# Spreading the top-2 expert choice over a step's other Vector work, and moving the last batch's gate exponential and rank matmul into the start of the expert phase

A Trainium2 kernel in raw Bass, reviewed for correctness before it was run.

## The reference

~~~python
import numpy as np
import jax
import jax.numpy as jnp
def _softmax(x, axis=-1):
    return jax.nn.softmax(x, axis=axis)
def _gelu(x):
    return jax.nn.gelu(x, approximate=True)
def _silu(x):
    return jax.nn.silu(x)
def _sigmoid(x):
    return jax.nn.sigmoid(x)
def _layernorm(x, axis=-1, eps=1e-05):
    m = jnp.mean(x, axis=axis, keepdims=True)
    v = jnp.var(x, axis=axis, keepdims=True)
    return (x - m) / jnp.sqrt(v + eps)
def _scatter_add(tgt, idx, src, axis=0):
    return tgt.at[idx].add(src)
def _segment_sum(src, seg, n):
    return jax.ops.segment_sum(src, seg, n)
kernel_name = 'mk_seq_preln_d1_jaxref_r8_7d34bc'
def setup_inputs(seed: int=0):
    np.random.seed(seed)
    _w = jnp.asarray
    def _L0_attn_setup():
        import jax, jax.numpy as jnp
        import numpy as np
        key = jax.random.key(seed)
        k1, k2, k3 = jax.random.split(key, 3)
        N, S, D = (8, 256, 128)
        x = jax.random.normal(k1, (N, S, D), dtype=jnp.float32)
        std = np.sqrt(2.0 / D).astype(np.float32)
        w_lhs = jax.random.normal(k2, (1, 1, D), dtype=jnp.float32) * std
        w_rhs = jax.random.normal(k3, (1, 1, D), dtype=jnp.float32) * std
        return {'x': x, 'w_lhs': w_lhs, 'w_rhs': w_rhs}
    _L0_attn_in = _L0_attn_setup()
    def _L0_ffn_setup():
        import math
        import jax, jax.numpy as jnp
        import numpy as np
        TOP_K = 2
        _GELU_C = math.sqrt(2.0 / math.pi)
        def gelu_new(x):
            return 0.5 * x * (1.0 + jnp.tanh(_GELU_C * (x + 0.044715 * x * x * x)))
        key = jax.random.key(seed)
        ks = jax.random.split(key, 6)
        B, T, C, E, H = (2, 256, 128, 8, 512)
        s_in = 1.0 / math.sqrt(C)
        s_hid = 1.0 / math.sqrt(H)
        return {'x': jax.random.normal(ks[0], (B, T, C), dtype=jnp.float32), 'router_w': jax.random.normal(ks[1], (E, C), dtype=jnp.float32) * s_in, 'w_fc': jax.random.normal(ks[2], (E, C, H), dtype=jnp.float32) * s_in, 'b_fc': jax.random.normal(ks[3], (E, H), dtype=jnp.float32) * 0.02, 'w_proj': jax.random.normal(ks[4], (E, H, C), dtype=jnp.float32) * s_hid, 'b_proj': jax.random.normal(ks[5], (E, C), dtype=jnp.float32) * 0.02}
    _L0_ffn_in = _L0_ffn_setup()
    _d = {'L0_attn_x': _L0_attn_in['x'], 'L0_attn_w_lhs': _L0_attn_in['w_lhs'], 'L0_attn_w_rhs': _L0_attn_in['w_rhs'], 'L0_ffn_router_w': _L0_ffn_in['router_w'], 'L0_ffn_w_fc': _L0_ffn_in['w_fc'], 'L0_ffn_b_fc': _L0_ffn_in['b_fc'], 'L0_ffn_w_proj': _L0_ffn_in['w_proj'], 'L0_ffn_b_proj': _L0_ffn_in['b_proj']}
    _x0 = _d['L0_attn_x']
    _d['L0_attn_x'] = jax.random.normal(jax.random.fold_in(jax.random.key(seed), 1), (4, 1024, 128), dtype=_x0.dtype)
    del _x0
    return _d
def reference(L0_attn_x, L0_attn_w_lhs, L0_attn_w_rhs, L0_ffn_router_w, L0_ffn_w_fc, L0_ffn_b_fc, L0_ffn_w_proj, L0_ffn_b_proj):
    def _L0_attn_ref(x, w_lhs, w_rhs):
        import jax, jax.numpy as jnp
        import numpy as np
        lhs = x * w_lhs
        rhs = x * w_rhs
        scores = jnp.einsum('nsd,ntd->nst', lhs, rhs)
        attn = jax.nn.softmax(scores, axis=2)
        return jnp.einsum('nst,ntd->nsd', attn, x)
    def _L0_ffn_ref(x, router_w, w_fc, b_fc, w_proj, b_proj):
        import math
        import jax, jax.numpy as jnp
        import numpy as np
        TOP_K = 2
        _GELU_C = math.sqrt(2.0 / math.pi)
        def gelu_new(x):
            return 0.5 * x * (1.0 + jnp.tanh(_GELU_C * (x + 0.044715 * x * x * x)))
        B, T, C = x.shape
        E = router_w.shape[0]
        N = B * T
        xf = x.reshape(N, C)
        logits = xf @ router_w.T
        probs = jax.nn.softmax(logits, axis=-1)
        topk_probs, topk_idx = jax.lax.top_k(probs, TOP_K)
        topk_probs = topk_probs / jnp.sum(topk_probs, axis=-1, keepdims=True)
        combine = jnp.zeros((N, E), dtype=x.dtype).at[jnp.arange(N)[:, None], topk_idx].add(topk_probs)
        h = gelu_new(jnp.einsum('nc,ech->neh', xf, w_fc) + b_fc)
        out = jnp.einsum('neh,ehc->nec', h, w_proj) + b_proj
        y = jnp.einsum('nec,ne->nc', out, combine)
        return y.reshape(B, T, C)
    x = L0_attn_x
    x = x + _L0_attn_ref(_layernorm(x, axis=-1), L0_attn_w_lhs, L0_attn_w_rhs)
    x = x + _L0_ffn_ref(_layernorm(x, axis=-1), L0_ffn_router_w, L0_ffn_w_fc, L0_ffn_b_fc, L0_ffn_w_proj, L0_ffn_b_proj)
    return x
_drawn_inputs = setup_inputs
def setup_inputs(seed=0):
    import zlib
    import numpy as np
    out = dict(_drawn_inputs(seed))
    spreads = {}
    factors = {'L0_ffn_b_fc': 6.116, 'L0_ffn_b_proj': 4.093}
    for name, (base, spread) in spreads.items():
        noise = np.random.default_rng([zlib.crc32(name.encode()), seed]).standard_normal(out[name].shape)
        drawn = base * np.exp(spread * noise) if base else spread * noise
        out[name] = jnp.asarray(drawn.astype(out[name].dtype))
    for name, factor in factors.items():
        out[name] = (out[name] * factor).astype(out[name].dtype)
    return out
~~~

## The kernel before

This version passed the check below.

Parts that the change does not touch are left out, as marked.

~~~python
from contextlib import ExitStack
import concourse.bass as bass
from concourse import mybir
P = 128
F32 = mybir.dt.float32
F32R = mybir.dt.float32r
F16 = mybir.dt.float16
U32 = mybir.dt.uint32
I32 = mybir.dt.int32
ALU = mybir.AluOpType
ACT = mybir.ActivationFunctionType
AX_X = mybir.AxisListType.X
RMAX = bass.bass_isa.ReduceOp.max
EPS = 1e-5
TOP = 2.0 ** 14
def preln_attention_moe(nc, x, w_lhs, w_rhs, router_wT, w_fc, b_fc, w_proj, b_proj, out):
    NT = x.shape[1]
    D = x.shape[2]
    E = router_wT.shape[1]
    HID = w_fc.shape[2]
    HC = HID // P
    B = 4
    BT = NT // B
    S = BT * P
    N = NT * P
    K = 2
    ROW = D + 2
    H = 2
    W = H * P
    NB = 8
    NTILES = -(-((K * N + E * (W - 1)) // W) // NB) * NB
    EARLY = ((K * (N - S) - E * (W - 1)) // W) // NB * NB
    assert EARLY == 2 * NB
    NH = 4
    slots = nc.dram_tensor("slots", [E * N, ROW], F32, kind="Internal").ap()
    SPARE = K * N + E * W
    results = nc.dram_tensor("results", [SPARE + NTILES * W, D], F32, kind="Internal").ap()
    assert D == P and NT % (B * 8) == 0 and E == 8
    with ExitStack() as ctx:
        def sb(name, shape, dt):
            return ctx.enter_context(nc.sbuf_tensor(name, shape, dt))
        def sem(name):
            return ctx.enter_context(nc.semaphore(name))
# ... lines 44 to 87 left out
        scale_up = sb("scale_up", [P, 3], F32)
        scale_down = sb("scale_down", [P, 4], F32)
        logits = sb("logits", [P, NT, E], F32)
        best = sb("best", [P, BT, 2], F32)
        lg = sb("lg", [P, BT, E], F32)
        first_id = sb("first_id", [P, BT], F32)
        expert_id = sb("expert_id", [P, BT, E], F32)
        gap = sb("gap", [P, BT], F32)
        gate2 = sb("gate2", [P, BT], F32)
# ... lines 97 to 112 left out
        region = sb("region", [P, E], F32)
        count = sb("count", [P, E], F32)
        tiles_i = sb("tiles_i", [P, E], I32)
        tiles = sb("tiles", [P, E], F32)
        ends = [sb(f"ends{i}", [P, E], F32) for i in range(4)]
        last_row = sb("last_row", [P, E], F32)
        tile_id = sb("tile_id", [P, NTILES], F32)
        past = sb("past", [P, NTILES, E], F32)
        first = sb("first", [P, E], F32)
        used = sb("used", [P, E], F32)
        offset = sb("offset", [P, E], F32)
        expert_row = sb("expert_row", [P, NTILES, E], F32)
        of_expert = sb("of_expert", [P, NTILES], F32)
        tile_row = sb("tile_row", [P, NTILES], F32)
        tile_last = sb("tile_last", [P, NTILES], F32)
        digit = sb("digit", [P, NB], F32)
        digits = sb("digits", [P, NTILES // NB, NB], F32)
        turn_number = sb("turn_number", [P, NTILES // NB], F32)
        turn_experts = sb("turn_experts", [P, NTILES // NB], I32)
        tile_start = sb("tile_start", [P, NTILES], I32)
        skipped = sb("skipped", [P, NTILES], F32)
        place = sb("place", [P, H], F32)
        spare = sb("spare", [P, NTILES, H], F32)
        spare_row = sb("spare_row", [P, NTILES, H], F32)
        xs_all = raw_proj[:, 0:NB * H * ROW].rearrange("p (a h r) -> p a h r", a=NB, h=H)
        xs = [xs_all[:, a, :, :] for a in range(NB)]
        xT = sb("xT", [P, NH, 2 * W], F16)
        hid = raw_fc[:, :].rearrange("p (a c n) -> p a c n", a=NH, c=HC)
        hid_hi = h_parts[:, 0:NT // 2, :].rearrange("p t d -> p (t d)").rearrange("p (a c n) -> p a c n", a=NH, c=HC)
        hid_lo = h_parts[:, NT // 2:NT, :].rearrange("p t d -> p (t d)").rearrange("p (a c n) -> p a c n", a=NH, c=HC)
        biased = wide[:, :].rearrange("p (a h d) -> p a h d", a=NH, h=H)
# ... lines 144 to 146 left out
        bank = [ctx.enter_context(nc.psum_tensor(f"bank{i}", [P, 512], F32)) for i in range(2)]
        sc_ps = ctx.enter_context(nc.psum_tensor("sc_ps", [P, 4, 512], F32))
        av_ps = ctx.enter_context(nc.psum_tensor("av_ps", [P, 2, 512], F32))
# ... lines 150 to 176 left out
        ranks_made = sem("ranks_made")
        ranks_kept = sem("ranks_kept")
        qhi_made = sem("qhi_made")
        qlo_made = sem("qlo_made")
# ... lines 181 to 202 left out
        routed = sem("routed")
        logits_out = sem("logits_out")
        gap_made = sem("gap_made")
        waited_apart = sem("waited_apart")
        peak_made = sem("peak_made")
        peaks_made = sem("peaks_made")
        dve_chain = sem("dve_chain")
        route_chain = sem("route_chain")
        gate_exp = sem("gate_exp")
        w_split = sem("w_split")
# ... lines 213 to 238 left out
        N_CONSTS = 17
        block = ctx.enter_context(nc.Block())
        LAG = BT + 4
# ... lines 242 to 251 left out
        PIECES = BT
# ... lines 253 to 345 left out
        DIGIT = E.bit_length() - 1
# ... lines 347 to 369 left out
        def _(sp):
# ... lines 371 to 386 left out
            def load(k, a):
                start = sp.value_load(tile_start[0:1, bass.ds(k, 1)], min_val=0, max_val=E * N - W)
                if later(k, NB):
                    sp.wait_ge(returned[a], 16 * H * (k // NB))
                sp.dma_start(xs[a], slots[bass.ds(start, W), :].rearrange("(p h) r -> p h r", h=H)).then_inc(xs_in[a], 16)
            run_tiles(sp, no_experts, load, 0, 0, all_dispatched)
            for a in range(NB):
# ... lines 394 to 403 left out
        def _(pool):
# ... lines 405 to 418 left out
            for a in range(NB):
                ins = pool.memset(digit[:, a:a + 1], float(E ** a))
            ins.then_inc(consts, 1)
            pool.iota(place[:, :], pattern=[[1, H]], base=0, channel_multiplier=H,
                      allow_small_or_imprecise_dtypes=True).then_inc(consts, 1)
# ... lines 424 to 508 left out
            def step(k, a):
                if isinstance(k, int) and k < BT:
                    dispatch(NT - BT + k, a % 2)
                if later(k, 3):
# ... lines 513 to 515 left out
        def _(act):
            for b in range(B):
                at = bass.ds(b * BT, BT)
                cols = bass.ds(b * S, S)
                act.wait_ge(h_made, (b + 1) * BT)
                act.activation(h_parts[:, at, 0:D], h_tile[:, b % 2, :, :], ACT.Copy).then_inc(hhi_made, 1)
# ... lines 522 to 526 left out
            def make_q(v, a):
                if later(v, 2):
                    act.wait_ge(scored, v - 1)
                    act.wait_ge(qlo_made, v - 1)
                cols = bass.ds(v * P, P)
                act.activation(q_hi[:, a, :], hT[:, cols], ACT.Copy, scale=w_d[:, 2:3]).then_inc(qhi_made, 1)
            def make_prob(v, a):
                act.wait_ge(max_made, v + 1)
                if isinstance(v, int) and v < 2:
                    act.wait_ge(hlo_made, B)
                    act.wait_ge(h_turned, B)
# ... lines 538 to 540 left out
                act.activation(prob[:, a, :], scores[a], ACT.Exp, bias=neg_max[:, a:a + 1],
                               accum_out=row_sum[:, bass.ds(v, 1)]).then_inc(prob_made, 1)
            def make_prob_hi(v, a):
                act.activation(prob_hi[:, a, :], scores[a], ACT.Exp, bias=neg_max[:, a:a + 1]).then_inc(phi_made, 1)
            def step(u, a, j, b):
# ... lines 546 to 556 left out
                for i in pieces_at(u):
                    split_high(i)
                    split_high_proj(i)
                if later(u, BT) and j == 3:
                    gate_exps(b - 1)
            def split_high(i):
                raw, hi, lo, k = piece(i)
# ... lines 564 to 566 left out
            def split_high_proj(i):
                raw, hi, lo, k = piece(PIECES + i)
                act.wait_ge(wpr_scaled, i + 1)
                act.activation(hi, raw, ACT.Copy).then_inc(wprhi_made, 1)
            def gate_exps(b):
                act.wait_ge(gap_made, b + 1)
                act.activation(gate2[:, :], gap[:, :], ACT.Exp).then_inc(gate_exp, 1)
            def copy_h2T(v, a):
                act.wait_ge(h2_turned, v + 1)
                if later(v, 2):
                    act.wait_ge(routed, v - 1)
                act.activation(h2_parts[:, v, 0:D], h2[:, a, :], ACT.Copy).then_inc(h2hi_made, 1)
                act.activation(h2T[:, a, :], av_ps[:, a, 2 * D:3 * D], ACT.Copy).then_inc(h2T_made, 1)
            make_q(0, 0)
            make_q(1, 1)
            make_prob(0, 0)
            make_prob_hi(0, 0)
            make_q(2, 0)
            make_prob(1, 1)
            make_prob_hi(1, 1)
            make_q(3, 1)
            run_steps(act, step)
            copy_h2T(NT - 2, 0)
            copy_h2T(NT - 1, 1)
            gate_exps(B - 1)
            act.wait_ge(small_in, 48)
            expert = {}
            def copy_xT(k, a):
                act.wait_ge(xs_turned, k + 1)
                if later(k, NH):
                    act.wait_ge(fc_done, 2 * (k - NH + 1))
                act.activation(xT[:, a % NH, :], bank[a % 2][:, :].bitcast(F16)[:, 0:2 * W], ACT.Copy).then_inc(xT_made, 1)
            def gelu(k, a):
                e = expert[a]
                if later(k, NH):
                    act.wait_ge(hid_split, k - NH + 1)
                for c in range(HC):
                    if c % 2 == 0:
                        act.wait_ge(fc_done, k * 2 + c // 2 + 1)
                    act.activation(hid[:, a % NH, c, :], up_ps(a, c), ACT.Gelu_apprx_tanh,
                                   bias=bfc[:, e, c:c + 1], scale=scale_down[:, 0:1]).then_inc(gelu_done, 1)
            def gate(k, a):
                act.wait_ge(biased_made, k + 1)
                if later(k, NB):
                    act.wait_ge(returned[a], 16 * H * (k // NB))
                for h in range(H):
                    ins = act.activation(gated[a][h], biased[:, a % NH, h, :], ACT.Copy, scale=xs[a][:, h, D + 1:D + 2])
                ins.then_inc(gated_made, 1)
            def step(k, a):
                if tile_there(k + 1):
                    copy_xT(k + 1, (a + 1) % NB)
                if tile_there(k):
                    gelu(k, a)
                if later(k, 3):
                    gate(k - 3, (a - 3) % NB)
            act.wait_ge(table_made, 1)
            copy_xT(0, 0)
            run_tiles(act, expert_loader(act, expert), step, 3, 1, lambda: act.wait_ge(table_made, 2))
        @block.tensor
        def _(pe):
            pe.wait_ge(consts, N_CONSTS)
            for b in range(B):
                if b >= 2:
                    pe.wait_ge(hT_made, b - 1)
                for t in range(BT):
                    pe.wait_ge(h_made, b * BT + t + 1)
                    mm = pe.transpose(scores[b % 2][:, t * P:(t + 1) * P], h_tile[:, b % 2, t, :], ident[:, :])
                mm.then_inc(h_turned, 1)
            pe.wait_ge(hT_made, B)
            def score(v, a):
                pe.wait_ge(qhi_made, v + 1)
                pe.wait_ge(qlo_made, v + 1)
                if later(v, 2):
                    pe.wait_ge(phi_made, v - 1)
                first = (v // BT) * S
                for n in range(S // 512):
                    cols = bass.ds(first + n * 512, 512)
                    o = scores[a][:, n * 512:(n + 1) * 512]
                    pe.matmul(o, q_hi[:, a, :], hT_hi[:, cols], start=True, stop=False)
# ... lines 646 to 657 left out
            def attend(v, a):
                pe.wait_ge(pThi_made, v + 1)
                pe.wait_ge(pTlo_made, v + 1)
                if later(v, 2):
                    pe.wait_ge(att_made, v - 1)
                    pe.wait_ge(logits_out, v - 1)
                first = (v // BT) * BT
                for t in range(BT):
# ... lines 666 to 670 left out
            def step(u, a, j, b):
# ... lines 672 to 675 left out
                if later(u, 3):
                    route(u - 3, 1 - a)
                if later(u, BT) and j == 3:
                    pe.wait_ge(att_made, u - 1)
                    rank_batch(b - 1)
                turn(u, a)
                if later(u):
                    attend(u - 1, 1 - a)
                if later(u, BT) and j == 3:
                    pe.wait_ge(ranks_kept, b)
                if later(u, 2):
                    turn_h2(u - 2, a)
            def rank_batch(b):
                pe.wait_ge(taken_made, b + 1)
                pe.matmul(rank_ps[:, :], before[:, :], taken[:, :, :].rearrange("p t e -> p (t e)"), start=True, stop=False,
# ... lines 691 to 699 left out
            def route(v, a):
                pe.wait_ge(h2T_made, v + 1)
                pe.matmul(av_ps[:, a, 3 * D:3 * D + E], h2T[:, a, :], rwT[:, :], start=True, stop=True).then_inc(routed, 1)
            pe.wait_ge(hlo_made, B)
            pe.wait_ge(hTlo_made, 1)
            pe.wait_ge(small_in, 48)
            score(0, 0)
            score(1, 1)
            run_steps(pe, step)
            route(NT - 3, 1)
            attend(NT - 1, 1)
            turn_h2(NT - 2, 0)
            route(NT - 2, 0)
            turn_h2(NT - 1, 1)
            route(NT - 1, 1)
            rank_batch(B - 1)
            expert = {}
            def turn_slots(k, a):
                pe.wait_ge(xs_in[a], 16 * (k // NB + 1))
                if later(k, 2):
                    pe.wait_ge(xT_made, k - 1)
                o = bank[a % 2][:, :].bitcast(F16)
                for part in range(2):
                    for h in range(H):
                        x = xs[a][:, h, :].bitcast(F16)[:, part * D:(part + 1) * D]
                        mm = pe.transpose(o[:, part * W + h * P:part * W + (h + 1) * P], x, ident16[:, :])
                mm.then_inc(xs_turned, 1)
            def up(k, a):
                e = expert[a]
                pe.wait_ge(xT_made, k + 1)
                for c in range(HC):
                    if c % 2 == 0 and later(k, 2):
                        pe.wait_ge(gelu_done, (k - 2) * HC + c + 2)
                    o = up_ps(a, c)
                    w = slice(c * P, (c + 1) * P)
                    pe.matmul(o, wfc_hi[:, e, w], xT[:, a % NH, 0:W], start=True, stop=False, skip_group_check=True)
                    pe.matmul(o, wfc_hi[:, e, w], xT[:, a % NH, W:2 * W], start=False, stop=False, skip_group_check=True)
                    mm = pe.matmul(o, wfc_lo[:, e, w], xT[:, a % NH, 0:W], start=False, stop=True, skip_group_check=True)
                    if c % 2:
                        mm.then_inc(fc_done, 1)
            def down(k, a, of):
                e = of
                pe.wait_ge(hid_split, k + 1)
                if later(k, 2):
                    pe.wait_ge(biased_made, k - 1)
                for h in range(H):
                    s = slice(h * P, (h + 1) * P)
                    o = av_ps[:, a % 2, h * 2 * D:(h + 1) * 2 * D]
                    for c in range(HC):
                        pe.matmul(o, hid_hi[:, a % NH, c, s], wpr[:, e, c, :], start=(c == 0), stop=False, skip_group_check=True)
                        mm = pe.matmul(o[:, 0:D], hid_lo[:, a % NH, c, s], wpr[:, e, c, 0:D], start=False, stop=(c == HC - 1), skip_group_check=True)
                mm.then_inc(proj_done, 1)
            def step(k, a):
                if tile_there(k + 1):
                    turn_slots(k + 1, (a + 1) % NB)
                if tile_there(k):
                    up(k, a)
                if later(k, 2):
                    down(k - 2, (a - 2) % NB, expert[a - 2])
            pe.wait_ge(w_split, PIECES)
            pe.wait_ge(wpr_split, PIECES)
            pe.wait_ge(table_made, 1)
            turn_slots(0, 0)
            run_tiles(pe, expert_loader(pe, expert), step, 2, 1, lambda: pe.wait_ge(table_made, 2))
        @block.vector
        def _(dve):
            dve.wait_ge(w_in, 32)
            dve.tensor_tensor(w_d[:, 2:3], w_d[:, 0:1], w_d[:, 1:2], ALU.mult).then_inc(w_made, 1)
            def take_stats(b):
                dve.wait_ge(x_in[b], 16)
                if b >= 2:
                    dve.wait_ge(h_made, (b - 1) * BT)
                for t in range(BT):
                    ins = dve.bn_stats(stats[:, b % 2, t, :], res[:, b * BT + t, :])
                ins.then_inc(stats_made, 1)
                dve.wait_ge(stats_made, b + 1)
                for t in range(BT):
                    ins = dve.bn_aggr(moments[:, b % 2, t, :], stats[:, b % 2, t, :])
                ins.then_inc(moments_made, 1)
                dve.wait_ge(moments_made, b + 1)
                dve.tensor_scalar(var_eps[:, b % 2, :], moments[:, b % 2, :, 1], EPS, None, ALU.add).then_inc(var_made, 1)
            def normalise(b):
                dve.wait_ge(rstd_made, b + 1)
# ... lines 783 to 786 left out
                for t in range(BT):
                    dve.tensor_scalar(h_tile[:, b % 2, t, :], res[:, b * BT + t, :], moments[:, b % 2, t, 0:1],
                                      rstd[:, b % 2, t:t + 1], ALU.subtract, ALU.mult).then_inc(h_made, 1)
            def low_part(b):
                cols = bass.ds(b * S, S)
                dve.wait_ge(hT_made, b + 1)
                dve.tensor_tensor(hT_lo[:, cols], hT[:, cols], hT_hi[:, cols].bitcast(F32), ALU.subtract).then_inc(hTlo_made, 1)
# ... lines 794 to 802 left out
            chain = [0]
            def link(ins):
                chain[0] += 1
                ins.then_inc(dve_chain, 1)
                dve.wait_ge(dve_chain, chain[0])
            def find_peaks(i):
# ... lines 809 to 812 left out
                if i == PIECES:
                    dve.wait_ge(wpr_in, 16)
                dve.tensor_reduce(piece_peak[:, k, i % PIECES:i % PIECES + 1], flat, AX_X, ALU.max,
                                  apply_absolute_value=True).then_inc(piece_peaks, 1)
            def join_peaks():
                dve.wait_ge(piece_peaks, 2 * PIECES)
                dve.tensor_reduce(peak[:, 0:2], piece_peak[:, :, :], AX_X, ALU.max).then_inc(peak_made, 1)
                dve.wait_ge(small_in, 48)
                dve.tensor_reduce(peak[:, 2:3], bfc[:, :, :].rearrange("p e c -> p (e c)"), AX_X, ALU.max,
                                  apply_absolute_value=True).then_inc(peak_made, 1)
            def find_scales():
                dve.wait_ge(peaks_made, 1)
                link(dve.scalar_tensor_tensor(out=peaks[:, 2:3], in0=peaks[:, 0:1], scalar=float(D) ** 0.5 * D * 1.01,
                                              in1=peaks[:, 2:3], op0=ALU.mult, op1=ALU.add))
                link(dve.tensor_scalar(peaks[:, 0:3], peaks[:, 0:3], 2.0 ** -90, 2.0 ** 100, ALU.max, ALU.min))
                link(dve.tensor_scalar(pow2[:, :].bitcast(U32), peaks[:, 0:3].bitcast(U32), 0x7F800000, None, ALU.bitwise_and))
                link(dve.reciprocal(scale_up[:, :], pow2[:, :]))
                link(dve.tensor_scalar(scale_up[:, :], scale_up[:, :], TOP, None, ALU.mult))
                dve.sem_inc(scales_made, 1)
                link(dve.tensor_scalar(scale_down[:, 0:3], pow2[:, :], 1.0 / TOP, None, ALU.mult))
                link(dve.tensor_tensor(scale_down[:, 3:4], scale_down[:, 1:2], scale_down[:, 2:3], ALU.mult))
            def scale_proj(i):
                raw, hi, lo, k = piece(PIECES + i)
                dve.tensor_scalar(raw, raw, scale_up[:, k:k + 1], None, ALU.mult).then_inc(wpr_scaled, 1)
            def split_low(i):
                raw, hi, lo, k = piece(i)
                dve.wait_ge(whi_made, i + 1)
                dve.scalar_tensor_tensor(out=lo, in0=raw, scalar=scale_up[:, k:k + 1], in1=hi,
                                         op0=ALU.mult, op1=ALU.subtract).then_inc(w_split, 1)
            def split_q(v, a):
                dve.wait_ge(qhi_made, v + 1)
                dve.scalar_tensor_tensor(out=q_lo[:, a, :], in0=hT[:, bass.ds(v * P, P)], scalar=w_d[:, 2:3],
                                         in1=q_hi[:, a, :].bitcast(F32), op0=ALU.mult, op1=ALU.subtract).then_inc(qlo_made, 1)
            def split_h2(v, a):
                dve.wait_ge(h2hi_made, v + 1)
                dve.tensor_tensor(h2_parts[:, v, D:2 * D], h2[:, a, :], h2_parts[:, v, 0:D], ALU.subtract).then_inc(h2lo_made, 1)
            def row_max(v, a):
                dve.wait_ge(scored, v + 1)
                if later(v, 2):
                    dve.wait_ge(phi_made, v - 1)
                dve.tensor_reduce(neg_max[:, a:a + 1], scores[a], AX_X, ALU.max, negate=True).then_inc(max_made, 1)
            def invert(v, a):
                dve.wait_ge(prob_made, v + 1)
                dve.reciprocal(inv_sum[:, a:a + 1], row_sum[:, bass.ds(v, 1)]).then_inc(inv_made, 1)
            def add_attention(v, a):
                dve.wait_ge(inv_made, v + 1)
                dve.wait_ge(attended, v + 1)
                dve.scalar_tensor_tensor(out=att[:, a, :], in0=av_ps[:, a, 0:D], scalar=inv_sum[:, a:a + 1],
                                         in1=res[:, v, :], op0=ALU.mult, op1=ALU.add).then_inc(res_made, 1)
            def add_attention_low(v, a):
                dve.wait_ge(res_made, v + 1)
                dve.scalar_tensor_tensor(out=res[:, v, :], in0=av_ps[:, a, D:2 * D], scalar=inv_sum[:, a:a + 1],
                                         in1=att[:, a, :], op0=ALU.mult, op1=ALU.add).then_inc(att_made, 1)
            def take_stats2(v, a):
                wait_apart(dve, att_made, v + 1)
# ... lines 868 to 871 left out
            def take_var2(v, a):
                dve.wait_ge(ln2_moments, v + 1)
                dve.tensor_scalar(var2[:, a, :], moments2[:, a, 1:2], EPS, None, ALU.add).then_inc(ln2_var, 1)
            def make_h2(v, a):
                dve.wait_ge(ln2_rstd, v + 1)
                if later(v, 2):
                    dve.wait_ge(h2lo_made, v - 1)
                    dve.wait_ge(h2_turned, v - 1)
                dve.tensor_scalar(h2[:, a, :], res[:, v, :], moments2[:, a, 0:1], rstd2[:, a, :],
                                  ALU.subtract, ALU.mult).then_inc(h2_made, 1)
            def keep_logits(v, a):
                dve.wait_ge(routed, v + 1)
                dve.tensor_copy(logits[:, v, :], av_ps[:, a, 3 * D:3 * D + E]).then_inc(logits_out, 1)
            def bc(ap):
                return ap.unsqueeze(2).to_broadcast([P, BT, E])
            LINKS = 16
            done = [0]
            def route_link(b, ins):
                done[0] += 1
                ins.then_inc(route_chain, 1)
                dve.wait_ge(route_chain, b * LINKS + done[0])
            def best_expert(b, k):
                p = pick[k]
                if k == 0:
                    done[0] = 0
                    route_link(b, dve.tensor_copy(lg[:, :, :], logits[:, bass.ds(b * BT, BT), :]))
                route_link(b, dve.tensor_reduce(best[:, :, k], lg[:, :, :], AX_X, ALU.max))
                route_link(b, dve.tensor_tensor(p[:, :, :], lg[:, :, :], bc(best[:, :, k]), ALU.is_equal))
                route_link(b, dve.scalar_tensor_tensor(out=p[:, :, :], in0=p[:, :, :], scalar=-2.0 * E, in1=expert_id[:, :, :],
                                                       op0=ALU.mult, op1=ALU.add))
                route_link(b, dve.tensor_reduce(first_id[:, :], p[:, :, :], AX_X, ALU.min))
                route_link(b, dve.tensor_tensor(p[:, :, :], p[:, :, :], bc(first_id[:, :]), ALU.is_equal))
                if k == 0:
                    route_link(b, dve.scalar_tensor_tensor(out=lg[:, :, :], in0=p[:, :, :], scalar=-3e38, in1=lg[:, :, :],
                                                           op0=ALU.mult, op1=ALU.add))
                else:
                    dve.tensor_tensor(gap[:, :], best[:, :, 1], best[:, :, 0], ALU.subtract).then_inc(gap_made, 1)
                    dve.tensor_tensor(taken[:, 0:BT, :], pick[0][:, :, :], pick[1][:, :, :], ALU.add).then_inc(taken_made, 1)
            def keep_ranks(b):
                dve.wait_ge(ranked, b + 1)
                dve.tensor_tensor(rank[:, :, :], rank_ps[:, 0:BT * E].rearrange("p (t e) -> p t e", e=E),
                                  next_slot[:, :].unsqueeze(1).to_broadcast([P, BT, E]), ALU.add).then_inc(ranks_made, 1)
                dve.wait_ge(ranks_made, b + 1)
                dve.tensor_tensor(next_slot[:, :], next_slot[:, :], rank_ps[:, BT * E:(BT + 1) * E], ALU.add).then_inc(ranks_kept, 1)
            def find_slots(b):
                at = bass.ds(b * BT, BT)
                dve.wait_ge(gate_exp, b + 1)
                route_link(b, dve.tensor_scalar(gate_sum[:, :], gate2[:, :], 1.0, None, ALU.add))
                route_link(b, dve.reciprocal(gates[:, :, 0], gate_sum[:, :]))
                dve.tensor_tensor(gates[:, :, 1], gates[:, :, 0], gate2[:, :], ALU.mult).then_inc(slots_made, 1)
                for k in range(K):
                    route_link(b, dve.tensor_tensor(pick[k][:, :, :], pick[k][:, :, :], rank[:, :, :], ALU.mult))
                for k in range(K):
                    ins = dve.tensor_reduce(slot_f[:, :, k], pick[k][:, :, :], AX_X, ALU.add)
                ins.then_inc(slots_made, 1)
                dve.wait_ge(slots_made, 4 * b + 2)
                dve.tensor_copy(slot[:, at, :], slot_f[:, :, :]).then_inc(slots_made, 1)
                dve.tensor_copy(meta[:, at, :, 1], gates[:, :, :]).then_inc(slots_made, 1)
                if isinstance(b, int):
                    assert done[0] == LINKS, done[0]
                dve.wait_ge(slots_made, 4 * b + 4)
            def fill_stage(n, a):
                dve.wait_ge(dispatched[a], 16 + 16 * K * (n // 2))
                dve.tensor_copy(stage[a][:, :, D:ROW], meta[:, n, :, :]).then_inc(stage_made, 1)
                dve.tensor_copy(stage_slot[a][:, :], slot[:, n, :]).then_inc(stage_made, 1)
                dve.tensor_copy(stage[a][:, :, :].bitcast(F16)[:, :, 0:2 * D],
                                h2_parts[:, n, :].unsqueeze(1).to_broadcast([P, K, 2 * D])).then_inc(stage_made, 1)
            def step(u, a, j, b):
                if later(u, 3):
                    keep_logits(u - 3, 1 - a)
                if there(u + 2):
                    row_max(u + 2, a)
                if later(u):
                    invert(u - 1, 1 - a)
                if there(u + 3):
                    split_q(u + 3, 1 - a)
                if later(u, LAG):
                    fill_stage(u - LAG, a)
                if later(u, 3):
                    split_h2(u - 3, 1 - a)
                if later(u, BT) and j == 3:
                    keep_ranks(b - 1)
                dve.wait_ge(lo_turned, u + 1)
                if later(u, 2):
                    dve.wait_ge(attended, u - 1)
                dve.tensor_copy(probT_lo[:, a, :].bitcast(F32), turn_lo.bitcast(F32)).then_inc(pTlo_made, 1)
                if later(u, 2):
                    make_h2(u - 2, a)
                if later(u):
                    add_attention(u - 1, 1 - a)
                    add_attention_low(u - 1, 1 - a)
                    take_stats2(u - 1, 1 - a)
                    take_moments2(u - 1, 1 - a)
                    take_var2(u - 1, 1 - a)
                if isinstance(u, int) and u == 0:
                    for i in range(11, 2 * PIECES):
                        find_peaks(i)
                    join_peaks()
                if isinstance(u, int) and u == 1:
                    find_scales()
                for i in pieces_at(u):
                    scale_proj(i)
                    split_low(i)
                if later(u, BT) and j == 2:
                    best_expert(b - 1, 0)
                if later(u, BT) and j == 2:
                    best_expert(b - 1, 1)
                if later(u, BT) and j == 3:
                    find_slots(b - 1)
            dve.wait_ge(consts, N_CONSTS)
            split_q(0, 0)
            split_q(1, 1)
            for i in range(5):
                find_peaks(i)
            row_max(0, 0)
            find_peaks(5)
            row_max(1, 1)
            split_q(2, 0)
            for i in range(6, 11):
                find_peaks(i)
            run_steps(dve, step)
            keep_logits(NT - 3, 1)
# ... lines 994 to 998 left out
            add_attention_low(NT - 1, 1)
            take_stats2(NT - 1, 1)
            take_moments2(NT - 1, 1)
            take_var2(NT - 1, 1)
            make_table(dve, link, True, (0,))
            split_h2(NT - 3, 1)
            make_h2(NT - 1, 1)
            keep_logits(NT - 2, 0)
            for n in range(NT - LAG + 2, NT - BT):
                fill_stage(n, n % 2)
            split_h2(NT - 2, 0)
            make_table(dve, link, True, (1,))
            keep_logits(NT - 1, 1)
            split_h2(NT - 1, 1)
            dve.wait_ge(logits_out, NT)
            best_expert(B - 1, 0)
            best_expert(B - 1, 1)
            keep_ranks(B - 1)
            find_slots(B - 1)
            make_table(dve, link, False, (0,))
            expert = {}
            def keep_rows(k, a):
                dve.wait_ge(xs_in[a], 16 * (k // NB + 1))
                if later(k, NB):
                    dve.wait_ge(returned[a], 16 * H * (k // NB))
                dve.tensor_tensor(result_row[a][:, :], xs[a][:, :, D], spare_row[:, k, :], ALU.max).then_inc(row_made, 1)
            def split_hidden(k, a):
                dve.wait_ge(gelu_done, (k + 1) * HC)
                if later(k, NH):
                    dve.wait_ge(proj_done, k - NH + 1)
                h = hid[:, a % NH, :, :].rearrange("p c n -> p (c n)")
                hi = hid_hi[:, a % NH, :, :].rearrange("p c n -> p (c n)")
                lo = hid_lo[:, a % NH, :, :].rearrange("p c n -> p (c n)")
                dve.tensor_scalar(hi, h, scale_up[:, 2:3], None, ALU.mult).then_inc(split_hi, 1)
                dve.wait_ge(split_hi, k + 1)
                dve.scalar_tensor_tensor(out=lo, in0=h, scalar=scale_up[:, 2:3], in1=hi,
                                         op0=ALU.mult, op1=ALU.subtract).then_inc(hid_split, 1)
            def add_bias(k, a, of):
                e = of
# ... lines 1038 to 1041 left out
                y = biased[:, a % NH, :, :]
                dve.scalar_tensor_tensor(out=y, in0=o[:, :, 0, :], scalar=scale_down[:, 3:4],
                                         in1=bpr[:, bass.ds(e, 1), :].to_broadcast([P, H, D]), op0=ALU.mult, op1=ALU.add).then_inc(bias_added, 1)
                dve.wait_ge(bias_added, k + 1)
                dve.scalar_tensor_tensor(out=y, in0=o[:, :, 1, :], scalar=scale_down[:, 3:4],
                                         in1=y, op0=ALU.mult, op1=ALU.add).then_inc(biased_made, 1)
            def step(k, a):
                if isinstance(k, int) and k < BT:
                    fill_stage(NT - BT + k, a % 2)
                if isinstance(k, int) and k == BT:
                    make_table(dve, link, False, (1,))
                if tile_there(k):
# ... lines 1054 to 1059 left out
            for b in range(B):
# ... lines 1061 to 1063 left out
                dve.wait_ge(results_in[b], 16)
                dve.tensor_tensor(r, r, both[:, :, 0, :], ALU.add).then_inc(summed, 1)
                dve.wait_ge(summed, b + 1)
                dve.tensor_tensor(r, r, both[:, :, 1, :], ALU.add).then_inc(added, 1)
_INS = ['L0_attn_x', 'L0_attn_w_lhs', 'L0_attn_w_rhs', 'L0_ffn_router_w', 'L0_ffn_w_fc', 'L0_ffn_b_fc',
        'L0_ffn_w_proj', 'L0_ffn_b_proj']
def kernel(**inputs):
# ... lines 1071 to 1089 left out
    for name, a in laid.items():
        a = _np.ascontiguousarray(a)
        arrays[f"in_{name}_dram"] = a
        args.append(nc.dram_tensor(f"in_{name}_dram", a.shape, _mybir.dt.from_np(a.dtype), kind="ExternalInput").ap())
    out = nc.dram_tensor("out_0_dram", laid["x"].shape, _mybir.dt.float32, kind="ExternalOutput").ap()
    preln_attention_moe(nc, *args, out)
    r = _run(nc, [arrays], core_ids=[0])
    got = r.results[0]["out_0_dram"]
    return _np.ascontiguousarray(got.transpose(1, 0, 2)).reshape(n_b, n_s, d)
~~~

## The change

The Vector engine's chain of small dependent routing operations stalls on its own latency, so the change cuts it into thirteen numbered pieces and places them between the other operations of the step in which a batch is routed. For the last batch, TensorE now begins the first expert tiles before the rank matmul, and ScalarE copies the first transposed tile before the gate exponential. A one-column Gelu right after that exponential brings in the Gelu table ahead of the first real use. A new wait in `down` protects the PSUM that the rank matmul still occupies.

~~~diff
--- before.py
+++ after.py
@@ -124,8 +124,9 @@
         expert_row = sb("expert_row", [P, NTILES, E], F32)
         of_expert = sb("of_expert", [P, NTILES], F32)
         tile_row = sb("tile_row", [P, NTILES], F32)
         tile_last = sb("tile_last", [P, NTILES], F32)
+        gelu_ready = sb("gelu_ready", [P, 1], F32)
         digit = sb("digit", [P, NB], F32)
         digits = sb("digits", [P, NTILES // NB, NB], F32)
         turn_number = sb("turn_number", [P, NTILES // NB], F32)
         turn_experts = sb("turn_experts", [P, NTILES // NB], I32)
@@ -587,9 +588,8 @@
             make_q(3, 1)
             run_steps(act, step)
             copy_h2T(NT - 2, 0)
             copy_h2T(NT - 1, 1)
-            gate_exps(B - 1)
             act.wait_ge(small_in, 48)
             expert = {}
             def copy_xT(k, a):
                 act.wait_ge(xs_turned, k + 1)
@@ -620,8 +620,10 @@
                 if later(k, 3):
                     gate(k - 3, (a - 3) % NB)
             act.wait_ge(table_made, 1)
             copy_xT(0, 0)
+            gate_exps(B - 1)
+            act.activation(gelu_ready[:, :], scale_down[:, 0:1], ACT.Gelu_apprx_tanh)
             run_tiles(act, expert_loader(act, expert), step, 3, 1, lambda: act.wait_ge(table_made, 2))
         @block.tensor
         def _(pe):
             pe.wait_ge(consts, N_CONSTS)
@@ -711,9 +713,8 @@
             turn_h2(NT - 2, 0)
             route(NT - 2, 0)
             turn_h2(NT - 1, 1)
             route(NT - 1, 1)
-            rank_batch(B - 1)
             expert = {}
             def turn_slots(k, a):
                 pe.wait_ge(xs_in[a], 16 * (k // NB + 1))
                 if later(k, 2):
@@ -739,8 +740,10 @@
                         mm.then_inc(fc_done, 1)
             def down(k, a, of):
                 e = of
                 pe.wait_ge(hid_split, k + 1)
+                if isinstance(k, int) and k < 2:
+                    pe.wait_ge(ranks_kept, B)
                 if later(k, 2):
                     pe.wait_ge(biased_made, k - 1)
                 for h in range(H):
                     s = slice(h * P, (h + 1) * P)
@@ -753,8 +756,10 @@
                 if tile_there(k + 1):
                     turn_slots(k + 1, (a + 1) % NB)
                 if tile_there(k):
                     up(k, a)
+                if isinstance(k, int) and k == 0:
+                    rank_batch(B - 1)
                 if later(k, 2):
                     down(k - 2, (a - 2) % NB, expert[a - 2])
             pe.wait_ge(w_split, PIECES)
             pe.wait_ge(wpr_split, PIECES)
@@ -889,33 +894,44 @@
             def route_link(b, ins):
                 done[0] += 1
                 ins.then_inc(route_chain, 1)
                 dve.wait_ge(route_chain, b * LINKS + done[0])
-            def best_expert(b, k):
+            PICKS = 12
+            def pick_link(b, n):
+                if n:
+                    dve.wait_ge(route_chain, b * LINKS + n)
+                k = 0 if n < 7 else 1
                 p = pick[k]
-                if k == 0:
-                    done[0] = 0
-                    route_link(b, dve.tensor_copy(lg[:, :, :], logits[:, bass.ds(b * BT, BT), :]))
-                route_link(b, dve.tensor_reduce(best[:, :, k], lg[:, :, :], AX_X, ALU.max))
-                route_link(b, dve.tensor_tensor(p[:, :, :], lg[:, :, :], bc(best[:, :, k]), ALU.is_equal))
-                route_link(b, dve.scalar_tensor_tensor(out=p[:, :, :], in0=p[:, :, :], scalar=-2.0 * E, in1=expert_id[:, :, :],
-                                                       op0=ALU.mult, op1=ALU.add))
-                route_link(b, dve.tensor_reduce(first_id[:, :], p[:, :, :], AX_X, ALU.min))
-                route_link(b, dve.tensor_tensor(p[:, :, :], p[:, :, :], bc(first_id[:, :]), ALU.is_equal))
-                if k == 0:
-                    route_link(b, dve.scalar_tensor_tensor(out=lg[:, :, :], in0=p[:, :, :], scalar=-3e38, in1=lg[:, :, :],
-                                                           op0=ALU.mult, op1=ALU.add))
+                if n == 0:
+                    ins = dve.tensor_copy(lg[:, :, :], logits[:, bass.ds(b * BT, BT), :])
+                elif n in (1, 7):
+                    ins = dve.tensor_reduce(best[:, :, k], lg[:, :, :], AX_X, ALU.max)
+                elif n in (2, 8):
+                    ins = dve.tensor_tensor(p[:, :, :], lg[:, :, :], bc(best[:, :, k]), ALU.is_equal)
+                elif n in (3, 9):
+                    ins = dve.scalar_tensor_tensor(out=p[:, :, :], in0=p[:, :, :], scalar=-2.0 * E, in1=expert_id[:, :, :],
+                                                   op0=ALU.mult, op1=ALU.add)
+                elif n in (4, 10):
+                    ins = dve.tensor_reduce(first_id[:, :], p[:, :, :], AX_X, ALU.min)
+                elif n in (5, 11):
+                    ins = dve.tensor_tensor(p[:, :, :], p[:, :, :], bc(first_id[:, :]), ALU.is_equal)
+                elif n == 6:
+                    ins = dve.scalar_tensor_tensor(out=lg[:, :, :], in0=p[:, :, :], scalar=-3e38, in1=lg[:, :, :],
+                                                   op0=ALU.mult, op1=ALU.add)
                 else:
                     dve.tensor_tensor(gap[:, :], best[:, :, 1], best[:, :, 0], ALU.subtract).then_inc(gap_made, 1)
                     dve.tensor_tensor(taken[:, 0:BT, :], pick[0][:, :, :], pick[1][:, :, :], ALU.add).then_inc(taken_made, 1)
+                    return
+                ins.then_inc(route_chain, 1)
             def keep_ranks(b):
                 dve.wait_ge(ranked, b + 1)
                 dve.tensor_tensor(rank[:, :, :], rank_ps[:, 0:BT * E].rearrange("p (t e) -> p t e", e=E),
                                   next_slot[:, :].unsqueeze(1).to_broadcast([P, BT, E]), ALU.add).then_inc(ranks_made, 1)
                 dve.wait_ge(ranks_made, b + 1)
                 dve.tensor_tensor(next_slot[:, :], next_slot[:, :], rank_ps[:, BT * E:(BT + 1) * E], ALU.add).then_inc(ranks_kept, 1)
             def find_slots(b):
                 at = bass.ds(b * BT, BT)
+                done[0] = PICKS
                 dve.wait_ge(gate_exp, b + 1)
                 route_link(b, dve.tensor_scalar(gate_sum[:, :], gate2[:, :], 1.0, None, ALU.add))
                 route_link(b, dve.reciprocal(gates[:, :, 0], gate_sum[:, :]))
                 dve.tensor_tensor(gates[:, :, 1], gates[:, :, 0], gate2[:, :], ALU.mult).then_inc(slots_made, 1)
@@ -936,34 +952,53 @@
                 dve.tensor_copy(stage_slot[a][:, :], slot[:, n, :]).then_inc(stage_made, 1)
                 dve.tensor_copy(stage[a][:, :, :].bitcast(F16)[:, :, 0:2 * D],
                                 h2_parts[:, n, :].unsqueeze(1).to_broadcast([P, K, 2 * D])).then_inc(stage_made, 1)
             def step(u, a, j, b):
+                routed_here = later(u, BT) and j == 2
+                def choose(n):
+                    if routed_here:
+                        pick_link(b - 1, n)
                 if later(u, 3):
                     keep_logits(u - 3, 1 - a)
+                if routed_here:
+                    dve.wait_ge(logits_out, u - 2)
+                choose(0)
                 if there(u + 2):
                     row_max(u + 2, a)
+                choose(1)
                 if later(u):
                     invert(u - 1, 1 - a)
                 if there(u + 3):
                     split_q(u + 3, 1 - a)
+                choose(2)
                 if later(u, LAG):
                     fill_stage(u - LAG, a)
+                choose(3)
                 if later(u, 3):
                     split_h2(u - 3, 1 - a)
+                choose(4)
                 if later(u, BT) and j == 3:
                     keep_ranks(b - 1)
                 dve.wait_ge(lo_turned, u + 1)
                 if later(u, 2):
                     dve.wait_ge(attended, u - 1)
                 dve.tensor_copy(probT_lo[:, a, :].bitcast(F32), turn_lo.bitcast(F32)).then_inc(pTlo_made, 1)
+                choose(5)
                 if later(u, 2):
                     make_h2(u - 2, a)
+                choose(6)
                 if later(u):
                     add_attention(u - 1, 1 - a)
+                    choose(7)
                     add_attention_low(u - 1, 1 - a)
+                    choose(8)
                     take_stats2(u - 1, 1 - a)
+                    choose(9)
                     take_moments2(u - 1, 1 - a)
+                    choose(10)
                     take_var2(u - 1, 1 - a)
+                choose(11)
+                choose(12)
                 if isinstance(u, int) and u == 0:
                     for i in range(11, 2 * PIECES):
                         find_peaks(i)
                     join_peaks()
@@ -971,12 +1006,8 @@
                     find_scales()
                 for i in pieces_at(u):
                     scale_proj(i)
                     split_low(i)
-                if later(u, BT) and j == 2:
-                    best_expert(b - 1, 0)
-                if later(u, BT) and j == 2:
-                    best_expert(b - 1, 1)
                 if later(u, BT) and j == 3:
                     find_slots(b - 1)
             dve.wait_ge(consts, N_CONSTS)
             split_q(0, 0)
@@ -1010,10 +1041,10 @@
             make_table(dve, link, True, (1,))
             keep_logits(NT - 1, 1)
             split_h2(NT - 1, 1)
             dve.wait_ge(logits_out, NT)
-            best_expert(B - 1, 0)
-            best_expert(B - 1, 1)
+            for n in range(PICKS + 1):
+                pick_link(B - 1, n)
             keep_ranks(B - 1)
             find_slots(B - 1)
             make_table(dve, link, False, (0,))
             expert = {}
~~~

## The check

The check is the build for the chip, then a run in the instruction-level simulator with its race detector on. The run must end, and the outputs must be finite and agree with the reference within bounds. The ways it can end:

A. it passes
B. a data race: two accesses to the same memory (SBUF, PSUM or DRAM) that nothing orders, a PSUM bank conflict among them
C. a semaphore race: a wait that different increments can meet, or an increment or clear that is not ordered with a wait and can change what the wait sees
D. deadlock or hang: instructions wait on each other for ever, whether the build finds the cycle, the simulator stops, or the run times out
E. NaN or inf turns up in an output or on the way
F. wrong values: finite, but they differ from the reference by more than the check allows
G. a read of memory that was never written or still holds another tile's data, or an access out of bounds
H. the build refuses the kernel: no space, an operand or instruction that the hardware rules do not allow, or a check of the builder such as low-precision accumulation
I. the chip stops the program with an error

## The review, before the run

**Order across engines in the tail (highest risk).** The Vector engine now stops in `keep_ranks(B - 1)` until TensorE has run `turn_slots(0)`, `turn_slots(1)`, `up(0)` and then `rank_batch(B - 1)`.
- `turn_slots` for k = 0 and 1 waits only on `xs_in[a]`. Those loads should need only the first three batches (`EARLY` is 16 tiles) and the early table. On the Vector engine, the last early `fill_stage` calls and both `make_table(dve, link, True, ...)` calls precede the final picks.
- `up(0)` needs `xT_made` 1. ScalarE's `copy_xT(0, 0)` comes before `gate_exps(B - 1)`, and the `gelu_done` wait applies only from k = 2.
- `gate_exps(B - 1)` needs `gap_made` 4, from pick 12, before `keep_ranks`. Pick 0 needs `logits_out` 32, hence `route(NT - 1)` and `copy_h2T(NT - 1)`, which both stay ahead of the moved code.
- `find_slots(B - 1)` needs `gate_exp` 4, which depends on nothing later on the Vector engine.

No cycle closes in the visible code.

**PSUM under `rank_ps`.** Its declaration is not shown. `bank`, `sc_ps` and `av_ps` take 2 + 4 + 2 = 8 banks, so it must alias one of them. In the steady loop, `att_made, u - 1` precedes the matmul and `ranks_kept, b` precedes `turn_h2(u - 2, a)` with a = 1, which points to `av_ps[:, 1]`.

Between the moved matmul and its reader, TensorE runs `turn_slots` into `bank` and `up`, which by its waits should write `sc_ps`. The next `av_ps` writers are `down(0)` and `down(1)`, and both wait `ranks_kept, B`. Later `down` calls follow in program order. Earlier Vector reads of `av_ps` precede `taken_made` 4.

**Ordering lost by the moves.** TensorE reaches `turn_slots(0)` without the old `taken_made` wait. `attend(NT - 1)` already waited for `pThi_made` and `pTlo_made`, so the transposes in `bank` have been read. Score readers finish before the probabilities that `attend` consumes. `copy_xT(0)` writes the dedicated `xT` and reads `bank` after `xs_turned`.

**`route_chain` counts.** Picks 0 to 11 give 12 increments and pick 12 gives none. `find_slots` sets `done[0] = PICKS` and adds 2 + 2, so `LINKS` = 16 still holds. Each pick n > 0 waits for `b * LINKS + n`, so at most one increment is outstanding. Pick 0 starts after the previous `find_slots` waited for its sixteenth.

**Input to the picks.** At u = 8b + 2, `keep_logits(u - 3)` stores tile 8b - 1. The new wait `logits_out, u - 2` asks for exactly 8b, so batch b - 1 is complete.

**Picks against other work.** The interleaved calls do not touch `lg`, `best`, `first_id` or `pick`. Operations 0 to 6 use k = 0 and 7 to 11 use k = 1, in the old order. `choose(7)` to `choose(10)` sit under `if later(u)`, always true when u ≥ 10.

**Reuse of `gap`, `gate2`, `taken`.** The previous `find_slots` waited for `gate_exp` and finished reading `gate2` by `slots_made`. The previous `keep_ranks` waited for `ranked`. All three are free to rewrite.

**Static step conditions.** `k == 0` and `k < 2` need integer k. The Vector step already relies on integers through `k == BT`, so both branches are emitted.

**Warm-up Gelu.** `scale_down[:, 0:1]` is written under `link`, which waits for completion, and `gap_made` 4 orders ScalarE after it. The value is finite and small, and `gelu_ready` has no reader. The default bias is already used by the `Exp` in `gate_exps`. SBUF grows by four bytes per partition plus padding. The Trainium skill's PSUM page asks for ordering per bank and quadrant; the new operations read and write only SBUF.

**Numerics.** Arithmetic and tie breaking are unchanged.

The place deserving least trust is the moved `rank_batch(B - 1)`: it relies on the hidden placement of `rank_ps` and on early loads not depending on the last batch. The existing waits support both.

A 88%, B 4%, C 1%, D 3%, E 0.5%, F 1.5%, G 0.5%, H 1%, I 0.5%.

Forecast: A.

## The result

The version passed the check.

## Which parts matter

Each of these was run through the same check:

- the change without its part at lines 910 to 918 (from `def keep_ranks(b):`) of the kernel before: was refused by the build ("AssertionError: 4 /   line 1020, in _: run_steps(dve, step) /   line 246, in run_steps: step(u, u % 2, u % BT, u // BT)")

## Why

**Chain count, the place a run decides.** Picks 0 to 11 each end in `ins.then_inc(route_chain, 1)`, and pick 12 returns before it. `find_slots` then adds two links for the gate sum and reciprocal and two for the `pick` products. With `done[0] = PICKS` the waits run from `b * LINKS + 13` to `b * LINKS + 16`.

The run without lines 910 to 918 took out only that assignment, and the build stopped with "AssertionError: 4". That is the first call's own four links counted from zero, caught by `assert done[0] == LINKS, done[0]`.

Without the assertion that first call's waits would ask for 1 to 4 above `b * LINKS`, while the picks had already brought 12. They would hold nothing back, and the reciprocal could start before `gate_sum` had landed (not run).

**First pick's input.** The old chain began at the end of the step. Now pick 0 comes directly after `keep_logits(u - 3, 1 - a)`. At u = 10, `keep_logits(7)` gives the eighth increment, and `dve.wait_ge(logits_out, u - 2)` asks for 8. Leaving the wait out would let `lg` be copied beside the last logits write (not run).

**Order inside the chain.** Each pick n > 0 waits for `b * LINKS + n`, so it starts only after pick n - 1 has completed. The calls placed between picks touch none of `lg`, `best`, `first_id` or `pick`.

**Tail order.** On the Vector engine, `keep_ranks(B - 1)` precedes `find_slots(B - 1)`, which precedes every `split_hidden`. On TensorE, `rank_batch(B - 1)` stands in step 0 after `turn_slots(1)` and `up(0)`, and `down(0)` comes only at k = 2. In the printed code, nothing before the rank matmul needs the Vector engine to be past `keep_ranks`.

Placed after `down(0)`, the matmul would sit behind a wait for `hid_split`. The Vector engine would sit earlier, in `keep_ranks`, waiting for `ranked`, and neither could go on (not run). ScalarE has the same margin: `gate_exps(B - 1)` comes before the tile loop, so before any `gate` that waits on `biased_made`.

The pass also shows that the branch `isinstance(k, int) and k == 0` was emitted. Otherwise `ranked` would have stayed one short of the last `keep_ranks`.

**PSUM.** The waits around the loop's rank matmul suggest that `rank_ps` lies in `av_ps[:, 1]`. In the tail, `taken_made` 4 follows `dve.wait_ge(logits_out, NT)`, so the last logits have been read. ScalarE's last read of that bank is over too, because `route(NT - 1, 1)` waits for `h2T_made`. After the matmul, the first writers of `av_ps` are `down(0)` and `down(1)`, both behind `pe.wait_ge(ranks_kept, B)`.

**Not settled.** The definitions of `rank_ps` and `up_ps`, `run_tiles` and the load conditions are left out, so bank placement and early readiness of tiles 0 and 1 rest on inference and on the pass. `down` also waits on `hid_split`, which the Vector engine issues after `keep_ranks`, so the new `ranks_kept` wait may be partly redundant. No run left it out.

## On a chip

The Trainium skill's PSUM page says that two engines in one bank and quadrant at once raise a collision error and that a matmul's start flag clears written-bits over a whole bank in the quadrants it writes, so the moved rank matmul depends on the same waits holding under chip timing; nothing shown ran there. No timing is shown either, so neither the hiding of the chain's latency nor the early Gelu table load has been measured.

## The review in hindsight

The forecast was right. The deciding step was to follow the engines through the tail and count the chain: "Picks 0 to 11 give 12 increments and pick 12 gives none. `find_slots` sets `done[0] = PICKS` and adds 2 + 2". The run with that assignment left out failed on exactly this number, four against sixteen.

Two supports were thinner than the text suggests. For the static branches it argued from the Vector engine's `k == BT` to TensorE's `k == 0`, though `run_tiles` is left out. The pass bears this out for the rank branch, since the last `keep_ranks` needs its increment.

For the PSUM bank it listed only "Earlier Vector reads of `av_ps`". ScalarE also reads that bank in `copy_h2T`, and the line that orders this is `pe.wait_ge(h2T_made, v + 1)` in `route`. The conclusion stands.

## What to carry to other kernels

When a chain of dependent operations is cut up and its increments move to another function, recount the base that the remaining waits start from. A base that is too low can let a wait pass on earlier increments; here a build-time assertion on the total caught it. When work is delayed past the start of a later phase, check on every engine that nothing placed before it needs a result the delayed work unlocks.
